# A change to a kernel

A Trainium2 kernel in Tile for eight cores. Each change is traced through the code before it is run; then its result is given, and at the end why.

## The inputs

From the reference program:

~~~python
kernel_name = 'mk_adaln_d1_jaxref_r4_1ace7e'
~~~

The reference program's inputs, by name, type and shape, before any split over the cores:

~~~text
L0_attn_hidden_states: bfloat16 [4, 512, 1024]
L0_attn_in_proj_w: bfloat16 [1024, 4096]
L0_attn_conv_w: bfloat16 [2048, 4]
L0_attn_conv_b: bfloat16 [2048]
L0_attn_x_proj_w: bfloat16 [96, 2048]
L0_attn_dt_proj_w: bfloat16 [2048, 64]
L0_attn_dt_bias: bfloat16 [2048]
L0_attn_A_log: bfloat16 [2048, 16]
L0_attn_D_param: bfloat16 [2048]
L0_attn_out_proj_w: bfloat16 [1024, 2048]
L0_attn_dt_ln_w: bfloat16 [64]
L0_attn_B_ln_w: bfloat16 [16]
L0_attn_C_ln_w: bfloat16 [16]
L0_ffn_W_res: bfloat16 [16, 1024]
L0_ffn_W_pre: bfloat16 [4, 1024]
L0_ffn_W_post: bfloat16 [4, 1024]
L0_ffn_H_res_base: bfloat16 [4, 4]
L0_ffn_H_pre_base: bfloat16 [4]
L0_ffn_H_post_base: bfloat16 [4]
L0_ffn_gate: bfloat16 [1]
L0_ffn_W_branch: bfloat16 [256, 256]
L0_c: bfloat16 [4, 1024]
L0_wmod: bfloat16 [1024, 6144]
~~~

## The kernel

This version passes the check below. Parts that the changes do not touch are left out, as marked.

~~~python
import concourse.bass as bass
import concourse.tile as tile
from concourse import mybir
from concourse.libnrt import PhysicalAddress, get_dma_mask_from_physical, logical_to_physical_core_id
from concourse.masks import make_identity
F32 = mybir.dt.float32
BF = mybir.dt.bfloat16
A = mybir.AluOpType
AF = mybir.ActivationFunctionType
AX = mybir.AxisListType
ET = mybir.EngineType
GROUPS = [list(range(8))]
P = 128
L = 512
NT = 4
H = 1024
KH = 8
ND = 8
N = 16
R = 64
NA = 6
def input_shard_spec():
# ... lines 23 to 34 left out
def _phys(arm, logical):
    return logical_to_physical_core_id(logical, arm.node_id_4, trn_type="TRN2")
def kernel(tc, ins, outs):
    nc = tc.nc
    with tc.manual_schedule(engines={ET.PE, ET.Activation, ET.DVE, ET.Pool, ET.SP}):
        _body(tc, nc, ins, outs[0])
def _body(tc, nc, ins, out):
    x_d = ins["L0_attn_hidden_states"]
    def pool(name, **kw):
        return tc.sbuf_pool(name=name, bufs=1, **kw)
    with pool("const") as cp, tc.psum_pool(name="psum", bufs=1) as pp:
        xc = cp.tile([P, ND, L], BF, name="xc")
        sz = cp.tile([P, ND, L], BF, name="sz")
        woT = cp.tile([P, 16, H], BF, name="woT")
        yA = cp.tile([P, 2, NA, 256], BF, name="yA")
        yB = cp.tile([P, 2, ND - NA, 256], BF, name="yB")
        ysA = cp.tile([P, 2, NA, 256], BF, name="ysA")
        ysB = cp.tile([P, 2, ND - NA, 256], BF, name="ysB")
        modT = cp.tile([P, 8, 6], F32, name="modT")
        mods = cp.tile([P, 8, 6], F32, name="mods")
        AT = cp.tile([P, ND, N], F32, name="AT")
        w24T = cp.tile([P, KH, 24], BF, name="w24T")
        w24m = cp.tile([P, KH, 24], BF, name="w24m")
        wb = cp.tile([P, 2, 256], BF, name="wb")
        xtl = cp.tile([P, 2, H], BF, name="xtl")
        base = cp.tile([P, 24], F32, name="base")
        b24 = cp.tile([P, 24], F32, name="b24")
        gcol = cp.tile([P, 2], F32, name="gcol")
        Ddiag = cp.tile([P, ND, P], BF, name="Ddiag")
        gaD = cp.tile([P, KH, P], BF, name="gaD")
        hT = cp.tile([P, KH, L], BF, name="hT")
        wzB = cp.tile([P, KH, 512], BF, name="wzB")
        dpT = cp.tile([R, ND * P], BF, name="dpT")
        snT = cp.tile([R, L], BF, name="snT")
        bcT = cp.tile([32, L], BF, name="bcT")
        sn = cp.tile([P, NT, 96], BF, name="sn")
        cols = cp.tile([P, 24], F32, name="cols")
        cb1b = cp.tile([P, H], BF, name="cb1b")
        sbb = cp.tile([P, H], BF, name="sbb")
        gbb = cp.tile([P, H], BF, name="gbb")
        ident = cp.tile([P, P], BF, name="ident")
        mhalf = cp.tile([P, 8], F32, name="mhalf")
        def psmm(shape, dtype=F32):
            return pp.tile(shape, dtype, name="mm", tag="mm", bufs=3)
        def rsqrt(ap_, n):
            nc.gpsimd.tensor_tensor(out=ap_, in0=ap_, in1=mhalf[:, 0:n], op=A.pow)
        with pool("phase_a") as ap:
            x_sb = ap.tile([P, NT, H], BF, name="x_sb")
            c_sb = ap.tile([4, H], BF, name="c_sb")
            wmod = ap.tile([P, KH, 768], BF, name="wmod")
            wx = ap.tile([P, KH, 1024], BF, name="wx")
            wzA = ap.tile([P, KH, 512], BF, name="wzA")
            cw = ap.tile([P, ND, 4], BF, name="cw")
            rows = ap.tile([24, P], BF, name="rows")
            alog = ap.tile([P, ND, N], BF, name="alog")
            xpw = ap.tile([96, 1024], BF, name="xpw")
            dpw = ap.tile([P, ND, R], BF, name="dpw")
            lnw = ap.tile([P, 96], BF, name="lnw")
            w24 = ap.tile([24, H], BF, name="w24")
            bs = ap.tile([P, 25], BF, name="bs")
            xv = x_d[:, :, :].rearrange("b (t p) h -> p (b t) h", p=P)
            wmv = ins["L0_wmod"][:, :].rearrange("(k p) c -> p k c", p=P)
            wv = ins["L0_attn_in_proj_w"][:, :].rearrange("(k p) c -> p k c", p=P)
            mod_cc = tc.collective(replica_groups=GROUPS, shared_outs=[modT[:]], sems=1)
            cc = mod_cc.__enter__()
            nc.sync.dma_start(out=c_sb[:], in_=ins["L0_c"][:, :])
            nc.sync.dma_start(out=wmod[:, 0:4], in_=wmv[:, 0:4])
            nc.sync.dma_start(out=wmod[:, 4:8], in_=wmv[:, 4:8])
            nc.sync.dma_start(out=x_sb[:, 0:2, :], in_=xv[:, 0:2, :])
            nc.sync.dma_start(out=x_sb[:, 2:4, :], in_=xv[:, 2:4, :])
            pid = nc.sync.partition_id()
            half = nc.sync.snap(pid & 1)
            hc = nc.sync.snap(half * 1024)
            ht = nc.sync.snap(half * 256)
            make_identity(nc, ident[:])
            nc.gpsimd.memset(mhalf[:], -0.5)
            nc.gpsimd.dma_start(out=alog[:], in_=ins["L0_attn_A_log"][:, :].rearrange("(i p) n -> p i n", p=P))
            nc.gpsimd.dma_start(out=bs[:, 24:25], in_=ins["L0_ffn_gate"][:].partition_broadcast(P))
            nc.gpsimd.dma_start(out=cw[:], in_=ins["L0_attn_conv_w"][:, :].rearrange("(i p) k -> p i k", p=P))
            for q, key in enumerate(("L0_attn_conv_b", "L0_attn_dt_bias", "L0_attn_D_param")):
                nc.gpsimd.dma_start(out=rows[q * 8 : q * 8 + 8, :], in_=ins[key][:].rearrange("(i p) -> i p", p=P))
            for k in (0, 2):
                nc.sync.dma_start(out=wx[:, k : k + 2, :], in_=wv[:, k : k + 2, bass.ds(hc, 1024)])
            cps = psmm([P, KH, 4], BF)
            for k in range(KH):
                nc.tensor.transpose(cps[:, k, :], c_sb[:, k * P : (k + 1) * P], ident[0:4, 0:4])
            sc32 = ap.tile([P, KH, 4], F32, name="sc32")
            sc = ap.tile([P, KH, 2, 4], BF, name="sc")
            nc.scalar.activation(out=sc32[:], in_=cps[:], func=AF.Silu)
            nc.vector.tensor_copy(out=sc[:, :, 0, :], in_=sc32[:])
            nc.vector.tensor_sub(out=sc[:, :, 1, :], in0=sc32[:], in1=sc[:, :, 0, :])
            nc.scalar.activation(out=AT[:], in_=alog[:], func=AF.Exp)
            nc.scalar.activation(out=gcol[:, 0:1], in_=bs[:, 24:25], func=AF.Exp, scale=-1.0)
            mps = psmm([P, 6, 2, 4])
            for j in range(6):
                for k in range(KH):
                    nc.tensor.matmul(
                        mps[:, j].rearrange("p a b -> p (a b)"), wmod[:, k, j * P : (j + 1) * P],
                        sc[:, k].rearrange("p a b -> p (a b)"), start=(k == 0), stop=(k == KH - 1),
                    )
            mlo = ap.tile([P, 6, 4], F32, name="mlo")
            mhi = ap.tile([P, 6, 4], F32, name="mhi")
            nc.vector.tensor_copy(out=mlo[:], in_=mps[:, :, 1, :])
            nc.vector.tensor_add(out=mhi[:], in0=mps[:, :, 0, :], in1=mlo[:])
            nc.vector.tensor_copy(
                out=mods[:].rearrange("p (b two) j -> p b two j", two=2),
                in_=mhi[:].rearrange("p j b -> p b j").unsqueeze(2).to_broadcast([P, 4, 2, 6]),
            )
            (rs,) = cc.sems
            inc = cc.remote_dma_broadcast_einops(modT[:], mods[:], remote_sem=rs, rearrange="R p S f -> S p R f")
            cc.wait_inc(rs, inc, acquire=[modT[:]])
            mod_cc.__exit__(None, None, None)
            gate_d = nc.dram_tensor("mods_copy", [P, 48], F32)
            nc.sync.dma_start(out=gate_d[:, :], in_=mods[:].rearrange("p r j -> p (r j)"))
            for k in (4, 6):
                nc.sync.dma_start(out=wx[:, k : k + 2, :], in_=wv[:, k : k + 2, bass.ds(hc, 1024)])
            nc.sync.dma_start(out=xpw[:], in_=ins["L0_attn_x_proj_w"][:, :])
            nc.sync.dma_start(out=dpw[:], in_=ins["L0_attn_dt_proj_w"][:, :].rearrange("(i p) r -> p i r", p=P))
            for key, lo, n in (("L0_attn_dt_ln_w", 0, 64), ("L0_attn_B_ln_w", 64, 16), ("L0_attn_C_ln_w", 80, 16)):
                nc.sync.dma_start(out=lnw[:, lo : lo + n], in_=ins[key][:].partition_broadcast(P))
            nc.sync.dma_start(out=wzA[:], in_=wv[:, :, bass.ds(hc + 2048, 512)])
            nc.sync.dma_start(out=w24[0:16, :], in_=ins["L0_ffn_W_res"][:, :])
            nc.sync.dma_start(out=w24[16:20, :], in_=ins["L0_ffn_W_pre"][:, :])
            nc.sync.dma_start(out=w24[20:24, :], in_=ins["L0_ffn_W_post"][:, :])
            nc.sync.dma_start(out=wzB[:], in_=wv[:, :, bass.ds(hc + 2560, 512)])
            mv = modT[:].rearrange("p r j -> p (r j)")
            sa = mv[:, 0:8]
            ca1 = cp.tile([P, 8], F32, name="ca1")
            cb1 = cp.tile([P, 8], F32, name="cb1")
            xh = ap.tile([P, NT, H], BF, name="xh")
            agg = ap.tile([P, NT, 2], F32, name="agg")
            rst = ap.tile([P, NT], F32, name="rst")
            for t in range(NT - 1):
                st = ap.tile([P, 2, 6], F32, name="st", bufs=2)
# ... lines 169 to 171 left out
            asum = ap.tile([P, 3], F32, name="asum")
# ... lines 173 to 179 left out
            xpad = ap.tile([P, ND, L + 3], BF, name="xpad")
            nc.gpsimd.memset(xpad[:, :, 0:3], 0.0)
            nmr = ap.tile([P, NT], F32, name="nmr")
            nc.vector.tensor_mul(out=nmr[:], in0=agg[:, :, 0], in1=rst[:])
            nc.vector.tensor_scalar(out=nmr[:], in0=nmr[:], scalar1=-1.0, scalar2=None, op0=A.mult)
            for t in (0, 1, 2, 3):
                if t < 3:
                    nc.vector.tensor_scalar(out=xh[:, t, :], in0=x_sb[:, t, :], scalar1=agg[:, t, 0:1], scalar2=rst[:, t : t + 1], op0=A.subtract, op1=A.mult)
                else:
                    nc.scalar.activation(out=xh[:, t, :], in_=x_sb[:, t, :], func=AF.Identity, scale=rst[:, t : t + 1], bias=nmr[:, t : t + 1])
            rp = psmm([P, 24], BF)
            nc.tensor.transpose(rp[:], rows[:], ident[0:24, 0:24])
            nc.vector.tensor_copy(out=cols[:], in_=rp[:])
            cwf = ap.tile([P, ND, 4], F32, name="cwf")
            nc.vector.tensor_copy(out=cwf[:], in_=cw[:])
            c7 = ap.tile([P, 4, P], BF, name="c7")
            for k in range(4):
                nc.vector.tensor_scalar(out=c7[:, k, :], in0=ident[:], scalar1=cwf[:, 7, k : k + 1], scalar2=None, op0=A.mult)
            nc.vector.tensor_scalar(out=ca1[:], in0=mv[:, 8:16], scalar1=1.0, scalar2=None, op0=A.add)
            for k in range(KH):
                tp = psmm([P, L], BF)
                for t in range(NT):
                    nc.tensor.transpose(tp[:, t * P : (t + 1) * P], xh[:, t, k * P : (k + 1) * P], ident[:])
                if k % 2 == 0 or k == 7:
                    nc.vector.tensor_scalar(out=hT[:, k, :], in0=tp[:], scalar1=ca1[:, k : k + 1], scalar2=sa[:, k : k + 1], op0=A.mult, op1=A.add)
                else:
                    nc.scalar.activation(out=hT[:, k, :], in_=tp[:], func=AF.Identity, scale=ca1[:, k : k + 1], bias=sa[:, k : k + 1])
            nc.gpsimd.tensor_scalar(out=AT[:], in0=AT[:], scalar1=-1.0, scalar2=None, op0=A.mult)
            for i in range(ND):
                nc.gpsimd.tensor_tensor(out=Ddiag[:, i, :], in0=ident[:], in1=cols[:, 16 + i : 17 + i].to_broadcast([P, P]), op=A.mult)
            xpT = ap.tile([P, ND, 96], BF, name="xpT")
            sps = pp.tile([P, NT, 96], F32, name="yps", tag="yps", bufs=1)
            def xproj(i):
                for t in range(NT):
                    nc.tensor.matmul(sps[:, t, :], xc[:, i, t * P : (t + 1) * P], xpT[:, i, :], start=(i == 0 and t == 0), stop=(i == ND - 1 and t == NT - 1))
            def silu_x(i, src):
                nc.scalar.activation(out=xc[:, i, :], in_=src[:], func=AF.Silu, bias=cols[:, i : i + 1])
            def zproj_mm(i, ks=range(KH), ps=None):
                w = wzA if i < 4 else wzB
                o = (i % 4) * P
                if ps is None:
                    ps = psmm([P, L])
                for k in ks:
                    nc.tensor.matmul(ps[:], w[:, k, o : o + P], hT[:, k, :], start=(k == 0), stop=(k == KH - 1))
                return ps
            def zproj(i):
                ps = zproj_mm(i)
                nc.scalar.activation(out=sz[:, i, :], in_=ps[:], func=AF.Silu)
            accs = {}
            for i in range(ND):
# ... lines 230 to 233 left out
                if i < ND - 1:
                    acc = ap.tile([P, L], F32, name="acc", bufs=2)
# ... lines 236 to 242 left out
                if i == 0:
                    tp = psmm([P, ND, 96], BF)
                    for j in range(ND):
                        nc.tensor.transpose(tp[:, j, :], xpw[:, j * P : (j + 1) * P], ident[0:96, 0:96])
                    nc.scalar.copy(out=xpT[:], in_=tp[:])
                if i == 2:
                    tp = psmm([P, ND * P], BF)
                    for j in range(ND):
                        nc.tensor.transpose(tp[0:R, j * P : (j + 1) * P], dpw[:, j, :], ident[:])
                    nc.scalar.copy(out=dpT[:], in_=tp[0:R, :])
                if i == 6:
                    tp = psmm([P, KH, 24], BF)
                    for k in range(KH):
                        nc.tensor.transpose(tp[:, k, :], w24[:, k * P : (k + 1) * P], ident[0:24, 0:24])
                    nc.scalar.copy(out=w24T[:], in_=tp[:])
                if i >= 2:
                    xproj(i - 2)
# ... lines 260 to 265 left out
            smine = ap.tile([P, NT, 96], F32, name="smine")
            sother = ap.tile([P, NT, 96], F32, name="sother")
            nc.vector.tensor_copy(out=smine[:], in_=sps[:])
            with tc.collective(replica_groups=GROUPS, shared_outs=[sother[:]], sems=1, alternate_barrier_sems=True) as cc:
                (rs,) = cc.sems
                for arm in tc.SwitchCoreId([ET.Pool], n=128):
                    me = arm.logical
                    dst = PhysicalAddress.from_phys(_phys(arm, me ^ 1))
                    cc.remote_dma(
                        sother[:], smine[:], remote_sem=rs, pid=dst.pnc, routing_id=dst.rid,
                        dma_engine_mask=get_dma_mask_from_physical(arm.pa.phys, _phys(arm, me ^ 1)),
                    )
                cc.wait_inc(rs, 16, acquire=[sother[:]])
            for i in range(4):
                zproj(i)
            nc.vector.tensor_scalar(out=cb1[:], in0=mv[:, 32:40], scalar1=1.0, scalar2=None, op0=A.add)
            gg = cp.tile([P, 2, 8], F32, name="gg")
            gs = cp.tile([P, 2, 8], F32, name="gs")
            gab = mv.rearrange("p (s k) -> p s k", k=8)[:, 2::3, :]
            nc.vector.tensor_scalar(out=gs[:], in0=gab, scalar1=0.0, scalar2=None, op0=A.is_ge)
            nc.vector.tensor_scalar(out=gs[:], in0=gs[:], scalar1=2.0, scalar2=1.0, op0=A.mult, op1=A.subtract)
            nc.vector.tensor_mul(out=gg[:], in0=gab, in1=gs[:])
            nc.vector.tensor_scalar(out=gg[:], in0=gg[:], scalar1=0.25, scalar2=None, op0=A.max)
            nc.vector.tensor_mul(out=gg[:], in0=gg[:], in1=gs[:])
            for k in range(KH):
                nc.vector.tensor_scalar(out=gaD[:, k, :], in0=ident[:], scalar1=gg[:, 0, k : k + 1], scalar2=None, op0=A.mult)
            ssm = ap.tile([P, NT, 96], F32, name="ssm")
            ssq = ap.tile([P, NT, 96], F32, name="ssq")
            rr = ap.tile([P, NT], F32, name="rr")
            rr2 = ap.tile([P, NT, 2], F32, name="rr2")
# ... lines 296 to 315 left out
        with pool("phase_s", reuse_waits="tile") as sp:
            dt = sp.tile([P, ND, L], F32, name="dt")
            uT = sp.tile([P, ND, NT, P], BF, name="uT")
            Bd = sp.tile([P, N, NT, P], BF, name="Bd")
            Cb = sp.tile([P, N, L], BF, name="Cb")
            dAs = [sp.tile([P, 2, L], F32, name=f"dA{q}") for q in range(4)]
            def dtproj_mm(i):
                ps = psmm([P, L])
                nc.tensor.matmul(ps[:], dpT[:, i * P : (i + 1) * P], snT[:], start=True, stop=True)
                return ps
            def dtproj(i, ps=None):
                if ps is None:
                    ps = dtproj_mm(i)
                nc.scalar.activation(out=dt[:, i, :], in_=ps[:], func=AF.Softplus, bias=cols[:, 8 + i : 9 + i])
            def make_u(i, eng):
                u = sp.tile([P, L], BF, name="u", bufs=2)
                eng.tensor_tensor(out=u[:], in0=dt[:, i, :], in1=xc[:, i, :], op=A.mult)
                return u
            def make_uT(i, u, copy):
                tp = psmm([P, NT, P], BF)
                for t in range(NT):
                    nc.tensor.transpose(tp[:, t, :], u[:, t * P : (t + 1) * P], ident[:])
                copy(out=uT[:, i], in_=tp[:])
            def make_Bd(n, eng):
                eng.tensor_tensor(
                    out=Bd[:, n], in0=ident[:].unsqueeze(1).to_broadcast([P, NT, P]),
                    in1=sn[:, :, 64 + n : 65 + n].to_broadcast([P, NT, P]), op=A.mult,
                )
            for q in range(4):
                nc.gpsimd.memset(dAs[q][:, :, 0:1], 0.0)
            for i in range(2):
                dtproj(i)
            tp = psmm([P, L], BF)
            for t in range(NT):
                nc.tensor.transpose(tp[0:32, t * P : (t + 1) * P], sn[:, t, 64:96], ident[:])
            nc.vector.tensor_copy(out=bcT[:], in_=tp[0:32, :])
            cdram = nc.dram_tensor("c_rows", [N, L], BF)
            nc.sync.dma_start(out=cdram[:, :], in_=bcT[16:32, :])
            for q in range(4):
                nc.sync.dma_start(
                    out=Cb[:, q * 4 : (q + 1) * 4, :],
                    in_=cdram[q * 4 : (q + 1) * 4, :].partition_broadcast(P),
                )
            nc.sync.dma_start(out=wb[:], in_=ins["L0_ffn_W_branch"][:, :].rearrange("(k p) c -> p k c", p=P))
            bs2 = sp.tile([P, 24], BF, name="bs2")
            nc.sync.dma_start(out=bs2[:, 0:16], in_=ins["L0_ffn_H_res_base"][:, :].flatten().partition_broadcast(P))
            nc.sync.dma_start(out=bs2[:, 16:20], in_=ins["L0_ffn_H_pre_base"][:].partition_broadcast(P))
            nc.sync.dma_start(out=bs2[:, 20:24], in_=ins["L0_ffn_H_post_base"][:].partition_broadcast(P))
            nc.sync.dma_start(out=xtl[:], in_=x_d[0, bass.ds(ht, 256), :].rearrange("(t p) h -> p t h", p=P))
            make_Bd(0, nc.vector)
            u0 = make_u(0, nc.vector)
            make_Bd(1, nc.vector)
            make_uT(0, u0, nc.vector.tensor_copy)
            for n in range(2, 6):
                make_Bd(n, nc.vector)
            for n in range(6, 12):
                make_Bd(n, nc.gpsimd)
            wos = {}
            def load_wo(k):
                wo = sp.tile([P, 2048], BF, name="wo", bufs=2)
                wos[k] = wo
                nc.sync.dma_start(out=wo[:], in_=ins["L0_attn_out_proj_w"][k * P : (k + 1) * P, :])
            def wo_part(k, q):
                ps = psmm([P, 4, P])
                for e in range(4):
                    dti = q * 4 + e
                    nc.tensor.matmul(ps[:, e, :], wos[k][:, dti * P : (dti + 1) * P], gaD[:, k, :], start=True, stop=True)
                at(cnt + 2, lambda: nc.scalar.copy(out=woT[:, q * 4 : q * 4 + 4, k * P : (k + 1) * P], in_=ps[:]))
            def bcast_vec(col, dst, bias=0.0):
                for q in range(2):
                    ps = psmm([P, 512])
                    for e in range(4):
                        k = q * 4 + e
                        nc.tensor.matmul(ps[:, e * P : (e + 1) * P], col[:, k : k + 1].to_broadcast([P, P]), ident[:], start=True, stop=True)
                    at(cnt + 1 + q, lambda q=q, ps=ps: nc.scalar.copy(out=dst[:, q * 512 : (q + 1) * 512], in_=ps[:]))
            load_wo(0)
            load_wo(1)
            cbf = sp.tile([P, 3, 8], BF, name="cbf")
            held = {}
            def held_start(t, q):
                if (t, q) == (1, 1):
                    ps = pp.tile([P, 2, L], F32, name="db", tag="db", bufs=2)
                    held[t, q] = ps[:, 0, :]
                else:
                    ps = psmm([P, L])
                    held[t, q] = ps[:]
                nc.tensor.matmul(held[t, q], ident[:], xtl[:, t, q * 512 : (q + 1) * 512], start=True, stop=False)
            def held_mm(t, q, d, stop=False):
                h, i = divmod(d, ND)
                src = yA[:, h, i, t * P : (t + 1) * P] if i < NA else yB[:, h, i - NA, t * P : (t + 1) * P]
                nc.tensor.matmul(held[t, q], src, woT[:, d, q * 512 : (q + 1) * 512], start=False, stop=stop)
# ... lines 407 to 413 left out
            def exchange(src, dst):
                with tc.collective(replica_groups=GROUPS, shared_outs=[dst[:]], sems=1, alternate_barrier_sems=True) as cc:
                    (rs,) = cc.sems
                    for arm in tc.SwitchCoreId([ET.Pool], n=128):
# ... lines 418 to 436 left out
                        cc.remote_dma_fused(tr)
                    cc.wait_inc(rs, 16, acquire=[dst[:]])
            ypss = {}
            pend = []
            acts = {}
            def at(c, fn):
                acts.setdefault(c, []).append(fn)
            def finish_unit(unit):
                i, n2, g = unit
                if n2 == 0:
                    ypss[i] = pp.tile([P, L], F32, name="yps", tag="yps", bufs=1)
                    nc.tensor.matmul(ypss[i][:], Ddiag[:, i, :], xc[:, i, :], start=True, stop=False)
                for q in range(2):
                    nc.tensor.matmul(ypss[i][:], ident[:], g[:, q, :], start=False, stop=(n2 == N // 2 - 1 and q == 1))
                if n2 == N // 2 - 1:
                    ys = ysA[:, :, i, :] if i < NA else ysB[:, :, i - NA, :]
                    yt = ypss[i]
                    gate.append((i, ys, yt))
            def gate_y():
                i, ys, yt = gate.pop(0)
                nc.vector.tensor_tensor(
                    out=ys, in0=yt[:].rearrange("p (a b) -> p a b", a=2),
                    in1=sz[:, i, :].rearrange("p (a b) -> p a b", a=2), op=A.mult,
                )
                if i == NA - 1:
                    exchange(ysA, yA)
            gate = []
            LAG = 3
            gated = False
            cnt = 0
            us = {}
            for i in range(ND):
                for n2 in range(N // 2):
                    dA = dAs[cnt % 4]
                    if cnt == 2:
                        for q4 in range(4):
                            c2, q2 = divmod(q4, 2)
                            n = (n2 + c2) * 2 + q2
                            nc.scalar.activation(out=dAs[2 + c2][:, q2, 1:], in_=dt[:, i, 1:], func=AF.Exp, scale=AT[:, i, n : n + 1])
                        soft()
                    db = pp.tile([P, 2, L], F32, name="db", tag="db", bufs=2)
                    for q in range(2):
                        n = n2 * 2 + q
                        if cnt not in (2, 3):
                            nc.scalar.activation(out=dA[:, q, 1:], in_=dt[:, i, 1:], func=AF.Exp, scale=AT[:, i, n : n + 1])
                        for t in range(NT):
                            nc.tensor.matmul(db[:, q, t * P : (t + 1) * P], uT[:, i, t, :], Bd[:, n, t, :], start=True, stop=True)
                    if gate:
                        gate_y()
                        gated = True
                    hs = sp.tile([P, 2, L], BF, name="hs", bufs=4)
# ... lines 488 to 491 left out
                    g = sp.tile([P, 2, L], BF, name="g", bufs=4)
# ... lines 493 to 495 left out
                    if gated:
                        gated = False
                    else:
                        while len(pend) > LAG:
                            finish_unit(pend.pop(0))
                    if cnt in (0, 1):
                        for n in range(12 + 2 * cnt, 14 + 2 * cnt):
                            make_Bd(n, nc.gpsimd)
                    if cnt == 1:
                        pre = {j: dtproj_mm(j) for j in (2, 3, 4)}
                        def soft():
                            for j in (2, 3, 4):
                                dtproj(j, pre[j])
                            for j in (5, 6, 7):
                                dtproj(j)
                    if cnt in (6, 9, 12, 15):
                        zt = zproj_mm(cnt // 3 + 2, range(4))
                    if cnt in (7, 10, 13, 16):
                        j = (cnt - 1) // 3 + 2
                        zproj_mm(j, range(4, 8), zt)
                        at(cnt + 2, lambda j=j, zt=zt: nc.scalar.copy(out=sz[:, j, :], in_=zt[:]))
                    if cnt == 20:
                        nc.scalar.activation(out=sz[:, 4:8, :], in_=sz[:, 4:8, :], func=AF.Silu)
                    if n2 == 2 and i + 1 < ND:
                        us[i + 1] = make_u(i + 1, nc.gpsimd)
                    if n2 == 5 and i + 1 < ND:
                        make_uT(i + 1, us[i + 1], lambda out, in_: at(cnt + 2, lambda: nc.scalar.copy(out=out, in_=in_)))
                    for fn in acts.pop(cnt, ()):
                        fn()
                    if 18 <= cnt < 50:
# ... lines 526 to 566 left out
def _tail(tc, nc, out, tp_, pp, held, env):
    ident, mhalf, cb1b, sbb, gbb = (env[k] for k in ("ident", "mhalf", "cb1b", "sbb", "gbb"))
    w24m, b24, base, gcol, wb = (env[k] for k in ("w24m", "b24", "base", "gcol", "wb"))
    rsqrt = env["rsqrt"]
    xh = tp_.tile([P, 2, H], BF, name="xh")
    xhT = tp_.tile([P, 2, KH, P], BF, name="xhT")
    h2 = tp_.tile([P, 2, H], BF, name="h2")
    lgs = tp_.tile([P, 2, 24], F32, name="lgs")
    scr = tp_.tile([P, H], BF, name="scr")
    ms = tp_.tile([P, 2], F32, name="ms")
    rst = tp_.tile([P, 2], F32, name="rst")
    nmr = tp_.tile([P, 2], F32, name="nmr")
    agg = tp_.tile([P, 2, 2], F32, name="agg")
    st = tp_.tile([P, 2, 2, 6], F32, name="st")
    recv = tp_.tile([P, 8, 2, H], BF, name="recv")
    ob = tp_.tile([P, 2, H], BF, name="ob")
    x2s = tp_.tile([P, 2, H], F32, name="x2s")
    x2h = tp_.tile([P, 2, H], BF, name="x2h")
    x2l = tp_.tile([P, 2, H], BF, name="x2l")
    ttr = pp.tile([P, 2, KH, P], BF, name="db", tag="db", bufs=2)
    lps = pp.tile([P, 2, 24], F32, name="yps", tag="yps", bufs=1)
    def stats(t, q):
        nc.vector.bn_stats(out=st[:, t, q, :], in_=held[t, q])
    def var(t):
        nc.vector.bn_aggr(out=agg[:, t, :], in_=st[:, t])
        nc.vector.tensor_scalar(out=rst[:, t : t + 1], in0=agg[:, t, 1:2], scalar1=1e-5, scalar2=None, op0=A.add)
        rsqrt(rst[:, t : t + 1], 1)
    def norm(t):
        nc.vector.scalar_tensor_tensor(out=nmr[:, t : t + 1], in0=agg[:, t, 0:1], scalar=-1.0, in1=rst[:, t : t + 1], op0=A.mult, op1=A.mult)
        nc.scalar.activation(out=xh[:, t, 0:512], in_=held[t, 0], func=AF.Identity, scale=rst[:, t : t + 1], bias=nmr[:, t : t + 1])
        nc.vector.tensor_scalar(out=xh[:, t, 512:], in0=held[t, 1], scalar1=agg[:, t, 0:1], scalar2=rst[:, t : t + 1], op0=A.subtract, op1=A.mult)
        for k in range(KH):
            nc.tensor.transpose(ttr[:, t, k, :], xh[:, t, k * P : (k + 1) * P], ident[:])
    def h2_mul(t):
        nc.vector.tensor_mul(out=h2[:, t, :], in0=xh[:, t, :], in1=cb1b[:])
    def h2_add(t):
        nc.vector.tensor_add(out=h2[:, t, :], in0=h2[:, t, :], in1=sbb[:])
    def xh_evac(t):
        nc.scalar.copy(out=xhT[:, t], in_=ttr[:, t])
        for k in range(KH):
            nc.tensor.matmul(lps[:, t, :], xhT[:, t, k, :], w24m[:, k, :], start=(k == 0), stop=(k == KH - 1))
        nc.vector.tensor_add(out=lgs[:, t, :], in0=lps[:, t, :], in1=b24[:])
    def square(t):
        nc.scalar.activation(out=scr[:], in_=h2[:, t, :], func=AF.Square, accum_out=ms[:, t : t + 1])
    def logits(t):
        nc.vector.tensor_scalar(out=ms[:, t : t + 1], in0=ms[:, t : t + 1], scalar1=1.0 / H, scalar2=1.1920929e-07, op0=A.mult, op1=A.add)
        rsqrt(ms[:, t : t + 1], 1)
        nc.vector.scalar_tensor_tensor(out=lgs[:, t, :], in0=lgs[:, t, :], scalar=ms[:, t : t + 1], in1=base[:], op0=A.mult, op1=A.add)
# ... lines 615 to 624 left out
    norm(1)
    square(0)
    h2_mul(1)
    h2_add(1)
    xh_evac(1)
    square(1)
    logits(0)
    Z = [tp_.tile([P, 4, 4], F32, name=f"Z{t}") for t in range(2)]
    Z2 = [tp_.tile([P, 4, 4], F32, name=f"Y{t}") for t in range(2)]
    E_ = [tp_.tile([P, 4, 4], F32, name=f"E{t}") for t in range(2)]
    s1 = [tp_.tile([P, 4], F32, name=f"s1{t}") for t in range(2)]
    s2 = [tp_.tile([P, 4], F32, name=f"s2{t}") for t in range(2)]
    s3 = [tp_.tile([P, 4], F32, name=f"s3{t}") for t in range(2)]
    coef = [tp_.tile([P, 16], F32, name=f"coef{t}") for t in range(2)]
    cI = tp_.tile([P, 4, 4], F32, name="cI")
# ... lines 640 to 642 left out
    def rb(s):
        return s[:].unsqueeze(2).to_broadcast([P, 4, 4])
    def cbr(s):
        return s[:].unsqueeze(1).to_broadcast([P, 4, 4])
    def colv(z):
        return z[:].rearrange("p i j -> p j i")
    def chain(t):
        lres = lgs[:, t, 0:16].rearrange("p (i j) -> p i j", j=4)
        V = nc.vector
# ... lines 652 to 672 left out
    sm = tp_.tile([P, 4, 4], F32, name="sm")
    smr = tp_.tile([P, 4], F32, name="smr")
    smr2 = tp_.tile([P, 4], F32, name="smr2")
    dpre = tp_.tile([P, 2, 4, P], BF, name="dpre")
    dpost = tp_.tile([P, 2, 4, P], BF, name="dpost")
    xpT = tp_.tile([P, 2, 2, P], BF, name="xpT")
    yb = tp_.tile([P, 2, 256], BF, name="yb")
    ybg = tp_.tile([P, 2, 4, 256], BF, name="ybg")
    h2g = tp_.tile([P, 2, H], BF, name="h2g")
    fin = {}
    def softmax():
        V = nc.vector
        yield lambda: V.tensor_copy(out=sm[:].rearrange("p (t g) n -> p t g n", g=2), in_=lgs[:, :, 16:24].rearrange("p t (g n) -> p t g n", n=4))
        yield lambda: V.tensor_reduce(out=smr[:], in_=sm[:], axis=AX.X, op=A.max)
        yield lambda: (V.tensor_sub(out=sm[:], in0=sm[:], in1=smr[:].unsqueeze(2).to_broadcast([P, 4, 4])),
                       nc.scalar.activation(out=sm[:], in_=sm[:], func=AF.Exp))
        yield lambda: None
        yield lambda: None
        yield lambda: V.tensor_reduce(out=smr2[:], in_=sm[:], axis=AX.X, op=A.add)
        yield lambda: V.reciprocal(out=smr2[:], in_=smr2[:])
        yield lambda: (V.tensor_mul(out=sm[:], in0=sm[:], in1=smr2[:].unsqueeze(2).to_broadcast([P, 4, 4])), mid())
    def mid():
# ... lines 695 to 704 left out
        xps = pp.tile([P, 2, 2, P], F32, name="yps", tag="yps", bufs=1)
# ... lines 706 to 709 left out
        nc.scalar.copy(out=xpT[:], in_=xps[:])
        yps = pp.tile([P, 2, 256], F32, name="yps", tag="yps", bufs=1)
# ... lines 712 to 714 left out
        nc.scalar.copy(out=yb[:], in_=yps[:])
# ... lines 716 to 723 left out
        for t in range(2):
            fin[t] = pp.tile([P, 2, L], F32, name="db", tag="db", bufs=2)
# ... lines 726 to 731 left out
    dg = [tp_.tile([P, 16, P], BF, name=f"dg{t}") for t in range(2)]
    def diag(t, i, kind):
        lo, hi = i * 4, i * 4 + 4
# ... lines 735 to 745 left out
    def mix(t, order):
        for i in order:
            for j in range(4):
                nc.tensor.matmul(
                    fin[t][:, i // 2, (i % 2) * 256 : (i % 2 + 1) * 256], dg[t][:, i * 4 + j, :],
                    h2g[:, t, j * 256 : (j + 1) * 256], start=False, stop=(j == 3 and i in stops(order)),
                )
    def stops(order):
        return [max((i for i in order if i // 2 == q), key=order.index) for q in range(2)]
    c0, c1, sf = list(chain(0)), list(chain(1)), list(softmax())
    pos = 0
    def run0():
        nonlocal pos
        if pos < len(c0):
            c0[pos]()
            pos += 1
            if pos == len(c0):
                diag(0, 0, "act")
                diag(0, 2, "pool")
                diag(0, 1, "act")
                diag(0, 3, "pool")
                mix(0, (0, 2, 1, 3))
                nc.scalar.copy(out=ob[:, 0, 0:512], in_=fin[0][:, 0, :])
                nc.scalar.copy(out=ob[:, 0, 512:], in_=fin[0][:, 1, :])
    run0()
    run0()
    logits(1)
    for k, op in enumerate(c1):
        run0()
        op()
        if k >= 4 and sf:
            sf.pop(0)()
    diag(1, 0, "dve")
# ... lines 779 to 782 left out
    nc.scalar.copy(out=ob[:, 1, 0:512], in_=fin[1][:, 0, :])
    nc.vector.tensor_copy(out=ob[:, 1, 512:], in_=fin[1][:, 1, :])
    ov = out[:, :, :].rearrange("b (f t p) h -> p (b f) t h", p=P, t=2)
    with tc.collective(replica_groups=GROUPS, shared_outs=[recv[:]], sems=2, alternate_barrier_sems=True) as cc:
        sems = cc.sems
        for arm in tc.SwitchCoreId([ET.Pool, ET.SP], n=256):
# ... lines 789 to 798 left out
            else:
                cc.wait_entry_barrier(synchronizes=[recv[:]])
                tot = 0
                for s in range(1, 8):
                    tot += bin(get_dma_mask_from_physical(_phys(arm, root + s), rph)).count("1")
                for t in range(2):
                    cc.wait_inc(sems[t], tot, acquire=[recv[:, :, t]])
                    nc.sync.dma_start(out=ov[:, 0, t], in_=ob[:, t])
                    for s in range(1, 8):
                        nc.sync.dma_start(out=ov[:, s, t], in_=recv[:, s, t])
~~~

## The check

Each version is built for the chip and then run in the instruction-level simulator with its race detector on. The run must end, and the outputs must be finite and agree with the reference within bounds. A version can fail by a data race, a semaphore race, a deadlock, NaN or inf, wrong values, a read of memory that it has not written, or a refusal by the build. The simulator fills memory that was never written with NaN and refuses most reads of bytes that still belong to an earlier tile. Tile gives a tile its slot at its first write; tiles of one tag take their slots in the order in which the code first writes them, while other ready work may be reordered; a deadlock over slots is found when the kernel is built.

## Change 1, to the kernel above

~~~diff
--- before.py
+++ after.py
@@ -98,10 +98,10 @@
             mod_cc = tc.collective(replica_groups=GROUPS, shared_outs=[modT[:]], sems=1)
             cc = mod_cc.__enter__()
             nc.sync.dma_start(out=c_sb[:], in_=ins["L0_c"][:, :])
+            nc.sync.dma_start(out=x_sb[:, 0:1, :], in_=xv[:, 0:1, :])
+            nc.sync.dma_start(out=x_sb[:, 1:4, :], in_=xv[:, 1:4, :])
             nc.sync.dma_start(out=wmod[:, 0:4], in_=wmv[:, 0:4])
             nc.sync.dma_start(out=wmod[:, 4:8], in_=wmv[:, 4:8])
-            nc.sync.dma_start(out=x_sb[:, 0:2, :], in_=xv[:, 0:2, :])
-            nc.sync.dma_start(out=x_sb[:, 2:4, :], in_=xv[:, 2:4, :])
             pid = nc.sync.partition_id()
             half = nc.sync.snap(pid & 1)
             hc = nc.sync.snap(half * 1024)
@@ -113,7 +113,7 @@
             nc.gpsimd.dma_start(out=cw[:], in_=ins["L0_attn_conv_w"][:, :].rearrange("(i p) k -> p i k", p=P))
             for q, key in enumerate(("L0_attn_conv_b", "L0_attn_dt_bias", "L0_attn_D_param")):
                 nc.gpsimd.dma_start(out=rows[q * 8 : q * 8 + 8, :], in_=ins[key][:].rearrange("(i p) -> i p", p=P))
-            for k in (0, 2):
+            for k in (0,):
                 nc.sync.dma_start(out=wx[:, k : k + 2, :], in_=wv[:, k : k + 2, bass.ds(hc, 1024)])
             cps = psmm([P, KH, 4], BF)
             for k in range(KH):
@@ -123,44 +123,6 @@
             nc.scalar.activation(out=sc32[:], in_=cps[:], func=AF.Silu)
             nc.vector.tensor_copy(out=sc[:, :, 0, :], in_=sc32[:])
             nc.vector.tensor_sub(out=sc[:, :, 1, :], in0=sc32[:], in1=sc[:, :, 0, :])
-            nc.scalar.activation(out=AT[:], in_=alog[:], func=AF.Exp)
-            nc.scalar.activation(out=gcol[:, 0:1], in_=bs[:, 24:25], func=AF.Exp, scale=-1.0)
-            mps = psmm([P, 6, 2, 4])
-            for j in range(6):
-                for k in range(KH):
-                    nc.tensor.matmul(
-                        mps[:, j].rearrange("p a b -> p (a b)"), wmod[:, k, j * P : (j + 1) * P],
-                        sc[:, k].rearrange("p a b -> p (a b)"), start=(k == 0), stop=(k == KH - 1),
-                    )
-            mlo = ap.tile([P, 6, 4], F32, name="mlo")
-            mhi = ap.tile([P, 6, 4], F32, name="mhi")
-            nc.vector.tensor_copy(out=mlo[:], in_=mps[:, :, 1, :])
-            nc.vector.tensor_add(out=mhi[:], in0=mps[:, :, 0, :], in1=mlo[:])
-            nc.vector.tensor_copy(
-                out=mods[:].rearrange("p (b two) j -> p b two j", two=2),
-                in_=mhi[:].rearrange("p j b -> p b j").unsqueeze(2).to_broadcast([P, 4, 2, 6]),
-            )
-            (rs,) = cc.sems
-            inc = cc.remote_dma_broadcast_einops(modT[:], mods[:], remote_sem=rs, rearrange="R p S f -> S p R f")
-            cc.wait_inc(rs, inc, acquire=[modT[:]])
-            mod_cc.__exit__(None, None, None)
-            gate_d = nc.dram_tensor("mods_copy", [P, 48], F32)
-            nc.sync.dma_start(out=gate_d[:, :], in_=mods[:].rearrange("p r j -> p (r j)"))
-            for k in (4, 6):
-                nc.sync.dma_start(out=wx[:, k : k + 2, :], in_=wv[:, k : k + 2, bass.ds(hc, 1024)])
-            nc.sync.dma_start(out=xpw[:], in_=ins["L0_attn_x_proj_w"][:, :])
-            nc.sync.dma_start(out=dpw[:], in_=ins["L0_attn_dt_proj_w"][:, :].rearrange("(i p) r -> p i r", p=P))
-            for key, lo, n in (("L0_attn_dt_ln_w", 0, 64), ("L0_attn_B_ln_w", 64, 16), ("L0_attn_C_ln_w", 80, 16)):
-                nc.sync.dma_start(out=lnw[:, lo : lo + n], in_=ins[key][:].partition_broadcast(P))
-            nc.sync.dma_start(out=wzA[:], in_=wv[:, :, bass.ds(hc + 2048, 512)])
-            nc.sync.dma_start(out=w24[0:16, :], in_=ins["L0_ffn_W_res"][:, :])
-            nc.sync.dma_start(out=w24[16:20, :], in_=ins["L0_ffn_W_pre"][:, :])
-            nc.sync.dma_start(out=w24[20:24, :], in_=ins["L0_ffn_W_post"][:, :])
-            nc.sync.dma_start(out=wzB[:], in_=wv[:, :, bass.ds(hc + 2560, 512)])
-            mv = modT[:].rearrange("p r j -> p (r j)")
-            sa = mv[:, 0:8]
-            ca1 = cp.tile([P, 8], F32, name="ca1")
-            cb1 = cp.tile([P, 8], F32, name="cb1")
             xh = ap.tile([P, NT, H], BF, name="xh")
             agg = ap.tile([P, NT, 2], F32, name="agg")
             rst = ap.tile([P, NT], F32, name="rst")
@@ -187,6 +149,56 @@
                     nc.vector.tensor_scalar(out=xh[:, t, :], in0=x_sb[:, t, :], scalar1=agg[:, t, 0:1], scalar2=rst[:, t : t + 1], op0=A.subtract, op1=A.mult)
                 else:
                     nc.scalar.activation(out=xh[:, t, :], in_=x_sb[:, t, :], func=AF.Identity, scale=rst[:, t : t + 1], bias=nmr[:, t : t + 1])
+            mps = psmm([P, 6, 2, 4])
+            for j in range(6):
+                for k in range(KH):
+                    nc.tensor.matmul(
+                        mps[:, j].rearrange("p a b -> p (a b)"), wmod[:, k, j * P : (j + 1) * P],
+                        sc[:, k].rearrange("p a b -> p (a b)"), start=(k == 0), stop=(k == KH - 1),
+                    )
+            mlo = ap.tile([P, 6, 4], F32, name="mlo")
+            mhi = ap.tile([P, 6, 4], F32, name="mhi")
+            nc.vector.tensor_copy(out=mlo[:], in_=mps[:, :, 1, :])
+            nc.vector.tensor_add(out=mhi[:], in0=mps[:, :, 0, :], in1=mlo[:])
+            nc.vector.tensor_copy(
+                out=mods[:].rearrange("p (b two) j -> p b two j", two=2),
+                in_=mhi[:].rearrange("p j b -> p b j").unsqueeze(2).to_broadcast([P, 4, 2, 6]),
+            )
+            (rs,) = cc.sems
+            inc = cc.remote_dma_broadcast_einops(modT[:], mods[:], remote_sem=rs, rearrange="R p S f -> S p R f")
+            cc.wait_inc(rs, inc, acquire=[modT[:]])
+            mod_cc.__exit__(None, None, None)
+            gate_d = nc.dram_tensor("mods_copy", [P, 48], F32)
+            nc.sync.dma_start(out=gate_d[:, :], in_=mods[:].rearrange("p r j -> p (r j)"))
+            for k in (2, 4, 6):
+                nc.sync.dma_start(out=wx[:, k : k + 2, :], in_=wv[:, k : k + 2, bass.ds(hc, 1024)])
+            nc.sync.dma_start(out=xpw[:], in_=ins["L0_attn_x_proj_w"][:, :])
+            nc.sync.dma_start(out=dpw[:], in_=ins["L0_attn_dt_proj_w"][:, :].rearrange("(i p) r -> p i r", p=P))
+            for key, lo, n in (("L0_attn_dt_ln_w", 0, 64), ("L0_attn_B_ln_w", 64, 16), ("L0_attn_C_ln_w", 80, 16)):
+                nc.sync.dma_start(out=lnw[:, lo : lo + n], in_=ins[key][:].partition_broadcast(P))
+            nc.sync.dma_start(out=wzA[:], in_=wv[:, :, bass.ds(hc + 2048, 512)])
+            nc.sync.dma_start(out=w24[0:16, :], in_=ins["L0_ffn_W_res"][:, :])
+            nc.sync.dma_start(out=w24[16:20, :], in_=ins["L0_ffn_W_pre"][:, :])
+            nc.sync.dma_start(out=w24[20:24, :], in_=ins["L0_ffn_W_post"][:, :])
+            nc.sync.dma_start(out=wzB[:], in_=wv[:, :, bass.ds(hc + 2560, 512)])
+            mv = modT[:].rearrange("p r j -> p (r j)")
+            sa = mv[:, 0:8]
+            ca1 = cp.tile([P, 8], F32, name="ca1")
+            cb1 = cp.tile([P, 8], F32, name="cb1")
+            nc.vector.tensor_scalar(out=ca1[:], in0=mv[:, 8:16], scalar1=1.0, scalar2=None, op0=A.add)
+            tps = []
+            for kk in range(2):
+                tp = pp.tile([P, 4, L], BF, name="db", tag="db", bufs=2)
+                tps.append(tp)
+                for k in range(4):
+                    for t in range(NT):
+                        nc.tensor.transpose(tp[:, k, t * P : (t + 1) * P], xh[:, t, (kk * 4 + k) * P : (kk * 4 + k + 1) * P], ident[:])
+            for k in range(KH):
+                tp = tps[k // 4][:, k % 4, :]
+                if k % 2 == 0 or k == 7:
+                    nc.vector.tensor_scalar(out=hT[:, k, :], in0=tp, scalar1=ca1[:, k : k + 1], scalar2=sa[:, k : k + 1], op0=A.mult, op1=A.add)
+                else:
+                    nc.scalar.activation(out=hT[:, k, :], in_=tp, func=AF.Identity, scale=ca1[:, k : k + 1], bias=sa[:, k : k + 1])
             rp = psmm([P, 24], BF)
             nc.tensor.transpose(rp[:], rows[:], ident[0:24, 0:24])
             nc.vector.tensor_copy(out=cols[:], in_=rp[:])
@@ -194,17 +206,9 @@
             nc.vector.tensor_copy(out=cwf[:], in_=cw[:])
             c7 = ap.tile([P, 4, P], BF, name="c7")
             for k in range(4):
-                nc.vector.tensor_scalar(out=c7[:, k, :], in0=ident[:], scalar1=cwf[:, 7, k : k + 1], scalar2=None, op0=A.mult)
-            nc.vector.tensor_scalar(out=ca1[:], in0=mv[:, 8:16], scalar1=1.0, scalar2=None, op0=A.add)
-            for k in range(KH):
-                tp = psmm([P, L], BF)
-                for t in range(NT):
-                    nc.tensor.transpose(tp[:, t * P : (t + 1) * P], xh[:, t, k * P : (k + 1) * P], ident[:])
-                if k % 2 == 0 or k == 7:
-                    nc.vector.tensor_scalar(out=hT[:, k, :], in0=tp[:], scalar1=ca1[:, k : k + 1], scalar2=sa[:, k : k + 1], op0=A.mult, op1=A.add)
-                else:
-                    nc.scalar.activation(out=hT[:, k, :], in_=tp[:], func=AF.Identity, scale=ca1[:, k : k + 1], bias=sa[:, k : k + 1])
-            nc.gpsimd.tensor_scalar(out=AT[:], in0=AT[:], scalar1=-1.0, scalar2=None, op0=A.mult)
+                nc.gpsimd.tensor_tensor(out=c7[:, k, :], in0=ident[:], in1=cwf[:, 7, k : k + 1].to_broadcast([P, P]), op=A.mult)
+            gg = cp.tile([P, 2, 8], F32, name="gg")
+            gs = cp.tile([P, 2, 8], F32, name="gs")
             for i in range(ND):
                 nc.gpsimd.tensor_tensor(out=Ddiag[:, i, :], in0=ident[:], in1=cols[:, 16 + i : 17 + i].to_broadcast([P, P]), op=A.mult)
             xpT = ap.tile([P, ND, 96], BF, name="xpT")
@@ -250,6 +254,17 @@
                     for j in range(ND):
                         nc.tensor.transpose(tp[0:R, j * P : (j + 1) * P], dpw[:, j, :], ident[:])
                     nc.scalar.copy(out=dpT[:], in_=tp[0:R, :])
+                if i == 3:
+                    nc.vector.tensor_scalar(out=cb1[:], in0=mv[:, 32:40], scalar1=1.0, scalar2=None, op0=A.add)
+                    gab = mv.rearrange("p (s k) -> p s k", k=8)[:, 2::3, :]
+                    nc.vector.tensor_scalar(out=gs[:], in0=gab, scalar1=0.0, scalar2=None, op0=A.is_ge)
+                    nc.vector.tensor_scalar(out=gs[:], in0=gs[:], scalar1=2.0, scalar2=1.0, op0=A.mult, op1=A.subtract)
+                    nc.vector.tensor_mul(out=gg[:], in0=gab, in1=gs[:])
+                    nc.vector.tensor_scalar(out=gg[:], in0=gg[:], scalar1=0.25, scalar2=None, op0=A.max)
+                    nc.vector.tensor_mul(out=gg[:], in0=gg[:], in1=gs[:])
+                if i in (4, 5):
+                    for k in range(4 * (i - 4), 4 * (i - 4) + 4):
+                        nc.scalar.activation(out=gaD[:, k, :], in_=ident[:], func=AF.Copy, scale=gg[:, 0, k : k + 1])
                 if i == 6:
                     tp = psmm([P, KH, 24], BF)
                     for k in range(KH):
@@ -276,19 +291,11 @@
                         dma_engine_mask=get_dma_mask_from_physical(arm.pa.phys, _phys(arm, me ^ 1)),
                     )
                 cc.wait_inc(rs, 16, acquire=[sother[:]])
-            for i in range(4):
+            nc.scalar.activation(out=AT[:], in_=alog[:], func=AF.Exp)
+            nc.scalar.activation(out=gcol[:, 0:1], in_=bs[:, 24:25], func=AF.Exp, scale=-1.0)
+            nc.gpsimd.tensor_scalar(out=AT[:], in0=AT[:], scalar1=-1.0, scalar2=None, op0=A.mult)
+            for i in range(3):
                 zproj(i)
-            nc.vector.tensor_scalar(out=cb1[:], in0=mv[:, 32:40], scalar1=1.0, scalar2=None, op0=A.add)
-            gg = cp.tile([P, 2, 8], F32, name="gg")
-            gs = cp.tile([P, 2, 8], F32, name="gs")
-            gab = mv.rearrange("p (s k) -> p s k", k=8)[:, 2::3, :]
-            nc.vector.tensor_scalar(out=gs[:], in0=gab, scalar1=0.0, scalar2=None, op0=A.is_ge)
-            nc.vector.tensor_scalar(out=gs[:], in0=gs[:], scalar1=2.0, scalar2=1.0, op0=A.mult, op1=A.subtract)
-            nc.vector.tensor_mul(out=gg[:], in0=gab, in1=gs[:])
-            nc.vector.tensor_scalar(out=gg[:], in0=gg[:], scalar1=0.25, scalar2=None, op0=A.max)
-            nc.vector.tensor_mul(out=gg[:], in0=gg[:], in1=gs[:])
-            for k in range(KH):
-                nc.vector.tensor_scalar(out=gaD[:, k, :], in0=ident[:], scalar1=gg[:, 0, k : k + 1], scalar2=None, op0=A.mult)
             ssm = ap.tile([P, NT, 96], F32, name="ssm")
             ssq = ap.tile([P, NT, 96], F32, name="ssq")
             rr = ap.tile([P, NT], F32, name="rr")
@@ -343,12 +350,13 @@
                 )
             for q in range(4):
                 nc.gpsimd.memset(dAs[q][:, :, 0:1], 0.0)
-            for i in range(2):
-                dtproj(i)
+            dtproj(0)
             tp = psmm([P, L], BF)
             for t in range(NT):
                 nc.tensor.transpose(tp[0:32, t * P : (t + 1) * P], sn[:, t, 64:96], ident[:])
             nc.vector.tensor_copy(out=bcT[:], in_=tp[0:32, :])
+            z3 = pp.tile([P, L], F32, name="yps", tag="yps", bufs=1)
+            zproj_mm(3, ps=z3)
             cdram = nc.dram_tensor("c_rows", [N, L], BF)
             nc.sync.dma_start(out=cdram[:, :], in_=bcT[16:32, :])
             for q in range(4):
@@ -366,9 +374,9 @@
             u0 = make_u(0, nc.vector)
             make_Bd(1, nc.vector)
             make_uT(0, u0, nc.vector.tensor_copy)
-            for n in range(2, 6):
+            for n in range(2, 5):
                 make_Bd(n, nc.vector)
-            for n in range(6, 12):
+            for n in range(5, 12):
                 make_Bd(n, nc.gpsimd)
             wos = {}
             def load_wo(k):
@@ -468,12 +476,13 @@
             for i in range(ND):
                 for n2 in range(N // 2):
                     dA = dAs[cnt % 4]
+                    if cnt == 1:
+                        nc.scalar.copy(out=sz[:, 3, :], in_=z3[:])
                     if cnt == 2:
                         for q4 in range(4):
                             c2, q2 = divmod(q4, 2)
                             n = (n2 + c2) * 2 + q2
                             nc.scalar.activation(out=dAs[2 + c2][:, q2, 1:], in_=dt[:, i, 1:], func=AF.Exp, scale=AT[:, i, n : n + 1])
-                        soft()
                     db = pp.tile([P, 2, L], F32, name="db", tag="db", bufs=2)
                     for q in range(2):
                         n = n2 * 2 + q
@@ -498,15 +507,17 @@
                     else:
                         while len(pend) > LAG:
                             finish_unit(pend.pop(0))
+                    if cnt == 3:
+                        soft()
                     if cnt in (0, 1):
                         for n in range(12 + 2 * cnt, 14 + 2 * cnt):
                             make_Bd(n, nc.gpsimd)
                     if cnt == 1:
-                        pre = {j: dtproj_mm(j) for j in (2, 3, 4)}
+                        pre = {j: dtproj_mm(j) for j in (1, 2, 3)}
                         def soft():
-                            for j in (2, 3, 4):
+                            for j in (1, 2, 3):
                                 dtproj(j, pre[j])
-                            for j in (5, 6, 7):
+                            for j in (4, 5, 6, 7):
                                 dtproj(j)
                     if cnt in (6, 9, 12, 15):
                         zt = zproj_mm(cnt // 3 + 2, range(4))
@@ -515,8 +526,8 @@
                         zproj_mm(j, range(4, 8), zt)
                         at(cnt + 2, lambda j=j, zt=zt: nc.scalar.copy(out=sz[:, j, :], in_=zt[:]))
                     if cnt == 20:
-                        nc.scalar.activation(out=sz[:, 4:8, :], in_=sz[:, 4:8, :], func=AF.Silu)
-                    if n2 == 2 and i + 1 < ND:
+                        nc.scalar.activation(out=sz[:, 3:8, :], in_=sz[:, 3:8, :], func=AF.Silu)
+                    if n2 == 3 and i + 1 < ND:
                         us[i + 1] = make_u(i + 1, nc.gpsimd)
                     if n2 == 5 and i + 1 < ND:
                         make_uT(i + 1, us[i + 1], lambda out, in_: at(cnt + 2, lambda: nc.scalar.copy(out=out, in_=in_)))
@@ -605,12 +616,14 @@
         nc.scalar.copy(out=xhT[:, t], in_=ttr[:, t])
         for k in range(KH):
             nc.tensor.matmul(lps[:, t, :], xhT[:, t, k, :], w24m[:, k, :], start=(k == 0), stop=(k == KH - 1))
+    def lgs_add(t):
         nc.vector.tensor_add(out=lgs[:, t, :], in0=lps[:, t, :], in1=b24[:])
     def square(t):
         nc.scalar.activation(out=scr[:], in_=h2[:, t, :], func=AF.Square, accum_out=ms[:, t : t + 1])
-    def logits(t):
+    def ms_var(t):
         nc.vector.tensor_scalar(out=ms[:, t : t + 1], in0=ms[:, t : t + 1], scalar1=1.0 / H, scalar2=1.1920929e-07, op0=A.mult, op1=A.add)
         rsqrt(ms[:, t : t + 1], 1)
+    def logits(t):
         nc.vector.scalar_tensor_tensor(out=lgs[:, t, :], in0=lgs[:, t, :], scalar=ms[:, t : t + 1], in1=base[:], op0=A.mult, op1=A.add)
     stats(0, 0)
     stats(0, 1)
@@ -622,13 +635,15 @@
     h2_mul(0)
     h2_add(0)
     xh_evac(0)
+    lgs_add(0)
+    square(0)
     norm(1)
-    square(0)
+    ms_var(0)
     h2_mul(1)
     h2_add(1)
+    logits(0)
     xh_evac(1)
     square(1)
-    logits(0)
     Z = [tp_.tile([P, 4, 4], F32, name=f"Z{t}") for t in range(2)]
     Z2 = [tp_.tile([P, 4, 4], F32, name=f"Y{t}") for t in range(2)]
     E_ = [tp_.tile([P, 4, 4], F32, name=f"E{t}") for t in range(2)]
@@ -767,8 +782,12 @@
                 mix(0, (0, 2, 1, 3))
                 nc.scalar.copy(out=ob[:, 0, 0:512], in_=fin[0][:, 0, :])
                 nc.scalar.copy(out=ob[:, 0, 512:], in_=fin[0][:, 1, :])
-    run0()
-    run0()
+    for _ in range(3):
+        run0()
+    lgs_add(1)
+    ms_var(1)
+    for _ in range(3):
+        run0()
     logits(1)
     for k, op in enumerate(c1):
         run0()
~~~

### Trace

1. Inventory, in the diff's order.
 - SP loads of `x_sb` become 0:1 and 1:4, ahead of `wmod`.
 - `wx` k=2 moves to the later loop `(2, 4, 6)`.
 - `mps`, the mod collective and its following loads move below the `xh` normalisation; the exps of `AT` and `gcol` leave this place.
 - `hT` transposes use two `db` tiles `[P, 4, L]` BF instead of eight `mm` tiles.
 - `c7` moves to Pool; `gg`/`gs`/`cb1` move to i == 3, `gaD` to ACT at i in (4, 5).
 - `AT`, `gcol` and the negation move after the `sother` collective; `zproj` runs for 3.
 - phase_s: only `dtproj(0)` is early; `z3` (tag `yps`) takes `zproj_mm(3, ps=z3)`; Bd(5) moves to Pool.
 - Loop: `sz[:, 3]` copy at cnt 1, `soft()` at cnt 3, `pre` for 1, 2, 3, Silu on 3:8, `make_u` at n2 == 3.
 - Tail: `lgs_add` and `ms_var` are split out; six `run0()` calls precede the c1 loop.

2. Loads. `x_sb[:, 0:1]` and `[:, 1:4]` cover t = 0..3. `wx` gets k = 0:2 first, then 2:4, 4:6, 6:8, so all eight slices are written. `wzA`, `xpw`, `dpw`, `w24` and `wzB` are loaded in phase_a before their first uses in the text. `gate_d` reads `mods` after its writer. No byte loses its writer.

3. Mod collective. `mod_cc.__enter__()` stays; `remote_dma_broadcast_einops`, `wait_inc(rs, inc, acquire=[modT[:]])` and `__exit__` move together. Every printed read of `modT` through `mv` (`ca1`, `sa`, `gab`, `cb1`) is below the acquire. The single wait still has its single increment source, and the later collectives open after the exit.

4. PSUM sizes: `mm` 3 banks, `db` 2 × 4 KiB = 4 banks, `yps` 1 bank: 8 banks. The new `tp` is 4 × 512 × 2 B = 4 KiB, the same as `[P, 2, L]` F32. Each k takes 1 KiB, so k = 0,1 share bank 0 and k = 2,3 bank 1; a 128-column transpose never crosses a bank. The Trainium skill says BF transposes overwrite and land in place when pairs are aligned; 128 contiguous columns from a multiple of 256 B satisfy that. Could PE write a bank while DVE reads it? All sixteen transposes of each `tp` precede the evacuations in code, and the tile framework orders same-bank pairs. ACT on k=1 and DVE on k=0 share a bank, which the same bank tracking covers.

5. Operand legality. `c7` on Pool reads `ident` and `cwf`, both SBUF, in the form used for `Ddiag`. `gaD` on ACT is `func=AF.Copy` with a `[P,1]` scale from `gg[:, 0, k : k + 1]`; the Trainium skill gives ACTIVATE per-partition scale operands. `gg` is complete at i == 3 and read at i = 4 (k 0..3) and i = 5 (k 4..7). `gaD` is first used in `wo_part`, later.

6. `AT` is written by Exp and negated on Pool before phase_s; its printed readers are the cnt loop's Exps. `alog` and `bs` live in phase_a and are read within it. `gcol[:, 0:1]` is written ahead of the left-out lines after the collective.

7. Does `z3` collide on `yps`? `sps` was first, and its reader is the `smine` copy. `z3` is second, read by `nc.scalar.copy(out=sz[:, 3, :], in_=z3[:])` at cnt 1. The third is `ypss[0]`, in `finish_unit` once `len(pend) > 3`, which cannot happen by cnt 1 with one unit a trip. Slot order equals write order and the copy needs only the matmuls, so no cycle.

8. Where do `z3`'s weights live? `w = wzA if i < 4 else wzB` picks `wzA`, made by `ap.tile`, and phase_a has closed. This is the serious question. Bytes per partition before it: x_sb 8 KiB, c_sb 2, wmod 12, wx 16, so wzA is at 38..46 KiB of the phase region if tiles are packed in order. In phase_s: dt 0..16, uT 16..24, Bd 24..40, Cb 40..56. Overlap is with Bd[14], Bd[15] and Cb.

9. Who writes those first? In code, before z3: the `dAs` memsets (56 KiB onward), `dt[:, 0]`, `bcT`. Cb's DMAs and `make_Bd(0)` come after `zproj_mm(3, ps=z3)`. So at z3's place in the code the bytes still hold the weights. At run time Cb's DMA follows bcT rather than the matmuls, so it needs a wait on them. The pool says `reuse_waits="tile"`; a release depends on all accessors of its tile, and a slot is taken at first write. The z3 matmuls are accessors traced before Cb's and Bd's first writes, so both wait for them. If the pool's close froze the accessor list, this would be a race; no printed line says that it does.

10. Would that wait deadlock? z3 needs `hT`, wzA and the `yps` slot. The PE work ahead is dtproj(0) and the sn transposes, two `mm` tiles of three. Nothing there waits for Cb or Bd, so the wait is finite.

11. `soft()`. `pre` takes three `mm` slots at cnt 1; the next `mm` request is `dtproj_mm(4)` inside soft at cnt 3, after `dtproj(1)` frees one. cnt 2 asks only for `db`. The Exps of cnt 0..3 use `dt[:, 0]`. `make_u(1)` at n2 == 3 is below soft in the same trip, so `dt[:, 1]` is written; `make_uT` follows at n2 == 5.

12. `sz`: j = 4..7 are copied at cnt 9, 12, 15, 18, and slice 3 at cnt 1; Silu on 3:8 at cnt 20 precedes channel 3's gate, which falls after cnt 31. Channels 0..2 are done by `zproj`.

13. Tail. `square(0)` precedes `ms_var(0)`, then `logits(0)`, and `lgs_add(0)` is earlier; for t = 1 the order is `square(1)`, `lgs_add(1)`, `ms_var(1)`, `logits(1)`. `lgs_add(1)` reads `lps` before `mid()` reuses `yps`. `mid()` runs at the k = 11 pop; chain 0 now ends at k = len − 7, so `fin[0]` exists if len ≥ 19. The `chain` body is partly left out, so this stays open.

14. Weighing. The riskiest access is z3's read of `wzA` after its pool closed. It is closed, with less than full certainty, by the release depending on all accessors together with Cb and Bd being first written after z3. If that fails, a race on those bytes would come first, or a refused stale read. Everything else printed closes; the forecast is a pass with real doubt.

Verdict before the run: it passes the check (chance of passing: 57 in 100).

### Result

The version passed the check.

## Why change 1 passed

A near version read memory that it had not written, or went out of bounds:

~~~text
concourse.bass_interp.WorkerFailure: Worker process crashed during simulation: 1 (exit code 1), 2 (exit code 1), 3 (exit code 1), 4 (exit code 1), 5 (exit code 1), 6 (exit code 1), 7 (exit code 1), 8 (exit code 1)
Worker 1 raised RuntimeError: Attempt to read data for sbuf tensor dt_762 (id: 83) accessed memory that's potentially conflicting with
- x_sb_136 (line 82, id: 37)
(The other workers' errors are in this exception's `raised`, and on stderr.)
~~~

From that version to this one:

~~~diff
--- before.py
+++ after.py
@@ -528,5 +528,5 @@
                     if cnt == 20:
                         nc.scalar.activation(out=sz[:, 3:8, :], in_=sz[:, 3:8, :], func=AF.Silu)
-                    if n2 == 2 and i + 1 < ND:
+                    if n2 == 3 and i + 1 < ND:
                         us[i + 1] = make_u(i + 1, nc.gpsimd)
                     if n2 == 5 and i + 1 < ND:
~~~

The easiest place to break is the first read of `dt[:, 1, :]`. The change cuts the early `for i in range(2): dtproj(i)` to `dtproj(0)` and moves slice 1 into `soft()`, which now runs under `if cnt == 3:`. For i = 0, cnt equals n2, so `make_u(1, nc.gpsimd)` under `if n2 == 3 and i + 1 < ND:` falls in that same trip, below `soft()`. `dtproj(1, pre[1])` therefore writes the slice first in code, and the dependency tracking orders the Pool read after it.

In the near version the test was `n2 == 2`, one trip before `soft()`. The read then had no earlier writer in the code to wait for. With packed tiles `x_sb` takes bytes 0 to 8 KiB of the phase region and `dt[:, 1]` bytes 2 to 4 KiB, so those bytes still belonged to `x_sb`. The message names `dt_762` and `x_sb_136` but not the reader; the differing line moves only the `make_u` calls, and of these only `make_u(1)` stood above `soft()`, so the reader is `make_u(1)`. The rule is the check's own: most reads of an earlier tile's bytes are refused, this one among them.

The old kernel could keep `n2 == 2`, since its early `range(2)` loop had already written slice 1. Later slices are all written by `soft()` at cnt 3.

On a chip. No chip run of this version is shown, and a pass in the simulator leaves that open.

The trace in hindsight. The forecast was right. Step 11 decided it: it placed `make_u(1)` "below soft in the same trip, so `dt[:, 1]` is written", which is exactly the pair that the near version breaks. Step 14 nevertheless ranked `z3`'s read of `wzA` as the riskiest access and did not name this one. The doubt in steps 8 to 10, whether the closed pool still guards `wzA` until the `z3` matmuls end, rested on a guess about the pool's close; the passing run shows no race and no refused read there. Step 13's condition on the length of chain 0 rested on left-out lines; the pass settles that the built order works.

To carry over. When a producer is moved to a later trip of an unrolled loop, run the trip counter for the first consumer of each slice and check that the producer's call stands above it in code; a read traced before its write gets no dependency on it.
